# Residual graph network on a dense 4096-node adjacency, three aggregation passes

A Trainium2 kernel in raw Bass, and a series of changes to it. Each change is traced through the code, then its result is given.

The kernel makes three passes over a 4096 by 4096 adjacency matrix, with four trips per pass (one per 1024-row span) and 32 units per trip. The sync engine loads panels into four `raw` slots and the vector engine transposes them, two units ahead, into `turned`; the scalar, vector and Pool engines split values into `high` and `low` parts, and the tensor engine accumulates the products in PSUM. Pass 0 also multiplies untransposed blocks and sums degrees through `accum_out`; its projections go to `x2` and `p2`, are scaled by the inverse degrees, added to `x` and normalised again into `h_full`, `h_high` and `h_low`. Pass 1 produces `y_full`, `y_high` and `y_low` through the shared weight, bias and Silu, and pass 2 does the same with those, adds the result to `x2` and stores it. Counting semaphores order the engines, and each later pass begins with panels that the pass before it left in `raw`.

## The inputs

The reference program's inputs, by name, type and shape:

~~~text
x: float32 [4096, 128]
adj: float32 [4096, 4096]
L0_gnn_W_in: float32 [128, 128]
L0_gnn_W_out: float32 [128, 128]
L1_gnn_W: float32 [128, 128]
L1_gnn_b: float32 [128]
~~~

## The kernel

This version passes the check below.

~~~python
from contextlib import ExitStack
import concourse.bass as bass
from concourse import mybir
F32, F32R = mybir.dt.float32, mybir.dt.float32r
ACT = mybir.ActivationFunctionType
ALU = mybir.AluOpType
AX = mybir.AxisListType
N = 4096
D = 128
P = 128
NQ, R = 4, 32
SPAN = 1024
HALF = 512
ITERS = N // SPAN
NCX = SPAN // P
C = N // P
STRIPS = HALF // R
QCOLS = SPAN // NQ
PIECES = 2 * C // NCX
UPP = 4
UNITS = PIECES * UPP
PASS_UNITS = ITERS * UNITS
SLOTS = 4
TDEPTH = 4
ORDER = ((0, 1, 2, 3), (2, 3, 1, 0), (2, 0, 1, 3))
SLOT_OF = ((0, 2, 0, 2), (0, 2, 3, 1), (0, 1, 3, 2))
LEAD = 2
DVE_NORMS = (0, 4)
WHOLE = UNITS // 2
LOAD = 16 * NQ
EPS = 1e-5
def rows_of(ps, v):
    return v if ps == 1 else v * -1 + (ITERS - 1)
def half_of(ps, p):
    return 1 - p if ps == 1 else p
def block_at(ps, c):
    return NCX * ORDER[ps][c // NCX] + c % NCX
def blocks_after(u):
    return (u - 1,) * (u > 0) + (u,) * (u == UNITS - 1)
def gnn_kernel(nc, x, adj, w_in, w_out, w_sage, bias, out):
    ctx = ExitStack()
    with ctx:
        def sb(name, shape, dt=F32):
            return ctx.enter_context(nc.sbuf_tensor(name, shape, dt))
        def bank(name):
            return ctx.enter_context(nc.psum_tensor(name, [P, HALF], F32))
        def sem(name):
            return ctx.enter_context(nc.semaphore(name))
        raw = sb("raw", [P, SLOTS, STRIPS * QCOLS])
        turned = sb("turned", [P, TDEPTH, 2, HALF])
        high = sb("high", [P, 4, HALF], F32R)
        low = sb("low", [P, 4, HALF], F32R)
        h_full = sb("h_full", [P, C, D])
        h_high = sb("h_high", [P, C, D], F32R)
        h_low = sb("h_low", [P, C, D], F32R)
        y_full = sb("y_full", [P, C // 2, D])
        y_high = sb("y_high", [P, C // 2, D], F32R)
        y_low = sb("y_low", [P, C // 2, D], F32R)
        x2 = sb("x2", [P, C, D])
        p2 = sb("p2", [P, C, D])
        w_in_sb = sb("w_in_sb", [P, D])
        w_out_sb = sb("w_out_sb", [P, D])
        w_sage_sb = sb("w_sage_sb", [P, D])
        bias_low = sb("bias_low", [1, D], F32R)
        bias_parts = sb("bias_parts", [2, 4, D], F32R)
        ones = sb("ones", [2, P], F32R)
        row_part = sb("row_part", [P, ITERS * C])
        col_part = sb("col_part", [P, 2 * ITERS * C])
        stats = sb("stats", [P, NCX, 6])
        mean_var = sb("mean_var", [P, NCX, 2])
        var = sb("var", [P, 2, NCX])
        std = sb("std", [P, 2, NCX])
        inv_std = sb("inv_std", [P, 2, NCX])
        shift = sb("shift", [P, 2, NCX])
        deg = sb("deg", [P, 2, C])
        positive = sb("positive", [P, 2, C])
        inv_deg = sb("inv_deg", [P, 2, C])
        stage = y_full[:, :, :].rearrange("p (z c q) (t s) -> p z c (q t) s", z=2, c=NCX, t=4)
        nat_high = y_high[:, :, :].rearrange("p (two c) d -> p two (c d)", two=2)
        nat_low = y_low[:, :, :].rearrange("p (two c) d -> p two (c d)", two=2)
        x_rows = [x2, raw[:, 1, :].rearrange("p (c d) -> p c d", d=D)]
        small = p2[:, :, :].rearrange("p (z b) d -> p z (b d)", b=4)
        bias_row = p2[0:1, 0:4, :]
        late_stage = small[:, 2:4, :].rearrange("p z x -> p (z x)").rearrange(
            "p (c q s) -> p c q s", c=NCX, q=NQ)
        half_sum = [bank("half_sum0"), bank("half_sum1")]
        panel_sum = [bank("panel_sum0"), bank("panel_sum1")]
        project = [bank("project0"), bank("project1")]
        x_in = [sem(f"x_in{k}") for k in range(C // NCX)]
        w_loaded = sem("w_loaded")
        ones_set = sem("ones_set")
        bias_high_ready = sem("bias_high_ready")
        bias_low_ready = sem("bias_low_ready")
        bias_ready = sem("bias_ready")
        natural_in = [sem(f"natural_in{i}") for i in range(SLOTS)]
        nat_low_ready = sem("nat_low_ready")
        pool_nat_low_ready = sem("pool_nat_low_ready")
        slot_in = [sem(f"slot_in{i}") for i in range(SLOTS)]
        unit_turned = sem("unit_turned")
        high_ready = sem("high_ready")
        low_ready = sem("low_ready")
        pool_low_ready = sem("pool_low_ready")
        unit_used = sem("unit_used")
        natural_used = sem("natural_used")
        row_summed = sem("row_summed")
        half_staged = sem("half_staged")
        panel_staged = sem("panel_staged")
        project_done = sem("project_done")
        project_read = sem("project_read")
        dve_step = sem("dve_step")
        var_ready = sem("var_ready")
        std_ready = sem("std_ready")
        scale_ready = sem("scale_ready")
        h_written = sem("h_written")
        deg_ready = sem("deg_ready")
        x_added = sem("x_added")
        x_scaled = sem("x_scaled")
        p2_scaled = sem("p2_scaled")
        x2_ready = sem("x2_ready")
        h_high_ready = sem("h_high_ready")
        h_ready = sem("h_ready")
        y_high_ready = sem("y_high_ready")
        y_ready = sem("y_ready")
        swish_ready = sem("swish_ready")
        sum_ready = sem("sum_ready")
        stored = sem("stored")
        block = ctx.enter_context(nc.Block())
        def turned_slot(unit):
            return unit % TDEPTH
        def span_of(call):
            return ORDER[call // ITERS][call % ITERS]
        def loads_before(ps, v, e):
            if ps == 0:
                return v * (PIECES // 2) + e // 2
            return (ITERS * PIECES // 2 * (SLOT_OF[ps][e % SLOTS] % 2 == 0)
                    + ((ps - 1) * ITERS + v) * (PIECES // SLOTS) + e // SLOTS)
        def natural_block(b):
            return raw[:, 2 * (b // 4 % 2) + 1, SPAN * (b % 4):SPAN * (b % 4 + 1)]
        def split_free(ps, unit):
            return unit - 1 if ps == 0 else unit - 3
        def splits(ps, v, u):
            before = ps * PASS_UNITS + v * UNITS + u
            return before if ps == 0 or (ps == 1 and isinstance(v, int) and v == 0 and u < WHOLE) else before - WHOLE
        def splits_of_kind(ps, v, u):
            before = ps * (PASS_UNITS // 2) + v * (UNITS // 2) + u // 2
            return before if ps == 0 else before - WHOLE // 2
        def whole_unit(ps, v, u):
            return ps == 1 and isinstance(v, int) and v == 0 and u < WHOLE
        def wait_unless_none(eng, sem_, value):
            if not isinstance(value, int) or value > 0:
                eng.wait_ge(sem_, value)
        def load_x_spans(eng, at, spans):
            for k in spans:
                for q in range(NQ):
                    r0 = SPAN * k + QCOLS * q
                    eng.dma_start(x_rows[at][R * q:R * (q + 1), NCX * k:NCX * (k + 1), :],
                                  x[r0:r0 + QCOLS, :].rearrange("(c r) d -> r c d", r=R)).then_inc(x_in[k], 16)
        @block.sync
        def _(sp):
            def load_turned(ps, e, v):
                h, k, slot = half_of(ps, e // SLOTS), ORDER[ps][e % SLOTS], SLOT_OF[ps][e % SLOTS]
                for q in (1, 2, 3, 0):
                    src = adj[bass.ds(rows_of(ps, v) * SPAN + h * HALF, HALF), SPAN * k + QCOLS * q:SPAN * k + QCOLS * (q + 1)]
                    sp.dma_start(raw[R * q:R * (q + 1), slot, :].rearrange("p (g x) -> p g x", g=STRIPS),
                                 src.rearrange("(g s) x -> s g x", s=R)).then_inc(slot_in[slot], 16)
            def load_natural(i, v):
                e, part = divmod(i, 2)
                k, hh = divmod(e, 2)
                dst = raw[:, 2 * (e % 2) + 1, 2 * SPAN * part:2 * SPAN * (part + 1)]
                for q in (1, 2, 3, 0):
                    r0 = SPAN * k + QCOLS * q + P * hh + 2 * R * part
                    src = adj[r0:r0 + 2 * R, bass.ds(rows_of(0, v) * SPAN, SPAN)]
                    sp.dma_start(dst[R * q:R * (q + 1), :].rearrange("p (j x) -> p j x", j=2),
                                 src.rearrange("(j r) x -> r j x", r=R)).then_inc(natural_in[i % SLOTS], 16)
            def load_x(at, spans):
                load_x_spans(sp, at, spans)
            def pass0(v, first=None):
                for e in range(PIECES):
                    n = v * PIECES + e
                    if not isinstance(n, int) or n >= 2:
                        sp.wait_ge(unit_turned, (n - 1) * UPP)
                    load_turned(0, e, v)
                    for i in (2 * e, 2 * e + 1):
                        if first is not None and e == 0:
                            load_x(0, (2 + i,))
                        wait_unless_none(sp, natural_used, v * C + 2 * i - 6)
                        load_natural(i, v)
                    if first is not None and e == 0:
                        first()
            def store(v, g):
                sp.wait_ge(sum_ready, v * 2 + g + 1)
                k = rows_of(2, v)
                for q in range(NQ):
                    sp.dma_start(out[bass.ds(k * SPAN + QCOLS * q + P * g, P), :].rearrange("(j r) d -> r j d", r=R),
                                 x2[R * q:R * (q + 1), bass.ds(k * NCX + 4 * g, 4), :]).then_inc(stored, 16)
            def later_pass(ps, v, stores):
                for e in range(PIECES):
                    first = isinstance(v, int) and e < SLOTS
                    if first and (ps == 2 or e < 2):
                        slot = SLOT_OF[ps][e]
                        sp.wait_ge(slot_in[slot], LOAD * loads_before(ps, 0, e))
                        sp.sem_inc(slot_in[slot], LOAD)
                        continue
                    if first and e == 2:
                        sp.wait_ge(natural_used, ITERS * C - 4)
                        load_x(1, ORDER[1])
                        sp.wait_ge(natural_used, ITERS * C)
                    elif first:
                        sp.wait_ge(x_added, C)
                    else:
                        sp.wait_ge(unit_turned, ps * PASS_UNITS + v * UNITS + (e - 3) * UPP)
                    load_turned(ps, e, v)
                    if stores and e == 6:
                        store(v - 1, 0)
                        store(v - 1, 1)
            def load_weights():
                for dst, src in ((w_in_sb, w_in), (w_out_sb, w_out), (w_sage_sb, w_sage)):
                    sp.dma_start(dst[:, :], src).then_inc(w_loaded, 16)
                for j in range(4):
                    sp.dma_start(bias_row[:, j, :], bias.rearrange("(a d) -> a d", a=1)).then_inc(w_loaded, 16)
            load_x(0, (0, 1))
            pass0(0, load_weights)
            with sp.Fori(1, ITERS) as v:
                pass0(v)
            for ps in (1, 2):
                later_pass(ps, 0, False)
                with sp.Fori(1, ITERS) as v:
                    later_pass(ps, v, ps == 2)
            store(ITERS - 1, 0)
            store(ITERS - 1, 1)
            sp.wait_ge(stored, 2 * ITERS * LOAD)
        @block.vector
        def _(dve):
            steps = [0]
            def step(ins):
                steps[0] += 1
                ins.then_inc(dve_step, 1)
            def settle():
                dve.wait_ge(dve_step, steps[0])
            def turn(ps, v, u):
                unit = ps * PASS_UNITS + v * UNITS + u
                e, w = divmod(u, UPP)
                slot = SLOT_OF[ps][e % SLOTS]
                if w == 0:
                    dve.wait_ge(slot_in[slot], (loads_before(ps, v, e) + 1) * LOAD)
                wait_unless_none(dve, unit_used, unit - TDEPTH + 1)
                src = raw[:, slot, :].rearrange("p (g x) -> p g x", g=STRIPS)[:, :, 64 * w:64 * (w + 1)]
                dst = turned[:, turned_slot(u), :, :].rearrange("p c (g s) -> p g c s", s=R)
                nc.vector.transpose(dst, src).then_inc(unit_turned, 1)
            def split_low(ps, v, u):
                unit = ps * PASS_UNITS + v * UNITS + u
                dve.wait_ge(high_ready, splits(ps, v, u) + 1)
                wait_unless_none(dve, unit_used, split_free(ps, unit))
                t = turned[:, turned_slot(u), :, :]
                if ps == 0:
                    nc.vector.tensor_tensor(low[:, 0:2, :], t, high[:, 0:2, :].bitcast(F32),
                                            ALU.subtract).then_inc(low_ready, 1)
                else:
                    nc.vector.tensor_tensor(low[:, u % 4, :], t[:, 1, :], high[:, u % 4, :].bitcast(F32),
                                            ALU.subtract).then_inc(low_ready, 1)
            def stage_half(v, h):
                dve.wait_ge(unit_used, v * UNITS + (h + 1) * (UNITS // 2))
                if h == 0:
                    wait_unless_none(dve, project_done, v * 4)
                nc.vector.tensor_copy(stage[:, 0, :, 2 * h:2 * h + 2, :].rearrange("p c q s -> p q c s"),
                                      half_sum[h][:, :].rearrange("p (q c s) -> p q c s", q=2, s=R)
                                      ).then_inc(half_staged, 1)
            def keep_project(v, g):
                dve.wait_ge(project_done, v * 4 + g + 1)
                dst = (x2 if g < 2 else p2)[:, :, :].rearrange("p c d -> p (c d)")
                nc.vector.tensor_copy(dst[:, bass.ds(rows_of(0, v) * SPAN + (g % 2) * HALF, HALF)],
                                      project[g % 2][:, :]).then_inc(project_read, 1)
            def split_natural(v, b):
                dve.wait_ge(row_summed, v * C + b + 1)
                nc.vector.tensor_tensor(nat_low[:, b % 2, :], natural_block(b), nat_high[:, b % 2, :].bitcast(F32),
                                        ALU.subtract).then_inc(nat_low_ready, 1)
            def turn_ahead(ps, v, u):
                turn(ps, *((v, u) if u < UNITS else (v + 1, u - UNITS)))
            def pass0(v, prev, hooks={}):
                for u in range(UNITS):
                    turn_ahead(0, v, u + LEAD)
                    if u % 2 == 0:
                        split_low(0, v, u)
                    else:
                        split_natural(v, u - 1)
                    if prev is not None and u == 6:
                        stage_half(prev, 1)
                    if prev is not None and u in (12, 13, 16, 17):
                        keep_project(prev, {12: 0, 13: 1, 16: 2, 17: 3}[u])
                    if u == 20:
                        stage_half(v, 0)
                    if u in hooks:
                        hooks[u]()
            def moments(src, call):
                g, side = span_of(call), call % 2
                for j in range(NCX):
                    step(nc.vector.bn_stats(stats[:, j, :], src[:, NCX * g + j, :]))
                settle()
                for j in range(NCX):
                    step(nc.vector.bn_aggr(mean_var[:, j, :], stats[:, j, :]))
                settle()
                if call >= 2:
                    dve.wait_ge(h_written, call - 1)
                nc.vector.tensor_scalar(var[:, side, :], mean_var[:, :, 1], EPS, None, ALU.add).then_inc(var_ready, 1)
            def norm_scale(src, call):
                g, side = span_of(call), call % 2
                dve.wait_ge(std_ready, call + 1)
                step(nc.vector.reciprocal(inv_std[:, side, :], std[:, side, :]))
                settle()
                if call not in DVE_NORMS:
                    nc.vector.scalar_tensor_tensor(out=shift[:, side, :], in0=mean_var[:, :, 0], scalar=-1.0,
                                                   in1=inv_std[:, side, :], op0=ALU.mult, op1=ALU.mult
                                                   ).then_inc(scale_ready, 1)
                    return
                if call == ITERS:
                    dve.wait_ge(unit_used, PASS_UNITS)
                    dve.wait_ge(natural_used, ITERS * C)
                for j in range(NCX):
                    ins = nc.vector.tensor_scalar(h_full[:, NCX * g + j, :], src[:, NCX * g + j, :],
                                                  mean_var[:, j, 0:1], inv_std[:, side, j:j + 1],
                                                  ALU.subtract, ALU.mult)
                ins.then_inc(scale_ready, 1)
                dve.wait_ge(scale_ready, call + 1)
            def first_moments(g):
                dve.wait_ge(x_in[g], LOAD)
                moments(x_rows[0], g)
            def second_norm(i):
                g = span_of(ITERS + i)
                if i == 0:
                    blocks = range(NCX * g, NCX * (g + 1))
                    dve.wait_ge(x_in[g], 2 * LOAD)
                    for c in blocks:
                        nc.vector.scalar_tensor_tensor(out=x2[:, c, :], in0=x2[:, c, :], scalar=inv_deg[:, 0, c:c + 1],
                                                       in1=x_rows[1][:, c, :], op0=ALU.mult, op1=ALU.add
                                                       ).then_inc(x_added, 1)
                    dve.wait_ge(x_added, NCX)
                    for c in blocks:
                        step(nc.vector.scalar_tensor_tensor(out=x2[:, c, :], in0=p2[:, c, :],
                                                            scalar=inv_deg[:, 1, c:c + 1], in1=x2[:, c, :],
                                                            op0=ALU.mult, op1=ALU.add))
                    settle()
                else:
                    dve.wait_ge(x2_ready, i)
                moments(x2, ITERS + i)
                norm_scale(x2, ITERS + i)
            def split_bias():
                dve.wait_ge(bias_high_ready, 1)
                nc.vector.tensor_tensor(bias_low[:, :], bias_row[:, 0, :], bias_parts[0:1, 0, :].bitcast(F32),
                                        ALU.subtract).then_inc(bias_low_ready, 1)
            nc.vector.memset(ones[:, :].bitcast(F32), 1.0).then_inc(ones_set, 1)
            first_moments(0)
            norm_scale(x_rows[0], 0)
            first_moments(1)
            turn(0, 0, 0)
            turn(0, 0, 1)
            norm_scale(x_rows[0], 1)
            first_moments(2)
            def next_norm():
                norm_scale(x_rows[0], 2)
                first_moments(3)
            pass0(0, None, {0: next_norm, 2: lambda: norm_scale(x_rows[0], 3), 18: split_bias})
            with dve.Fori(1, ITERS) as v:
                pass0(v, v - 1)
            dve.wait_ge(row_summed, ITERS * C)
            dve.wait_ge(high_ready, PASS_UNITS)
            step(nc.vector.tensor_reduce(deg[:, 0, :], row_part[:, :].rearrange("p (v c) -> p c v", c=C),
                                         AX.X, ALU.add))
            step(nc.vector.tensor_reduce(deg[:, 1, :], col_part[:, :].rearrange("p (v c) -> p c v", c=C),
                                         AX.X, ALU.add))
            settle()
            step(nc.vector.tensor_scalar(positive[:, :, :], deg[:, :, :], 0.0, None, ALU.is_gt))
            settle()
            step(nc.vector.tensor_tensor(deg[:, :, :], deg[:, :, :], positive[:, :, :], ALU.mult))
            settle()
            step(nc.vector.tensor_tensor(deg[:, :, :], deg[:, :, :], positive[:, :, :], ALU.subtract))
            settle()
            step(nc.vector.tensor_scalar(deg[:, :, :], deg[:, :, :], 1.0, None, ALU.add))
            settle()
            nc.vector.reciprocal(inv_deg[:, :, :], deg[:, :, :]).then_inc(deg_ready, 1)
            dve.wait_ge(deg_ready, 1)
            second_norm(0)
            turn(1, 0, 2)
            turn(1, 0, 3)
            second_norm(1)
            def finish_y(v):
                for g in range(2):
                    dve.wait_ge(y_high_ready, v * 2 + g + 1)
                    nc.vector.tensor_tensor(y_low[:, bass.ds(v * 4 + 2 * g, 2), :],
                                            small[:, g, 0:2 * D].rearrange("p (c d) -> p c d", d=D),
                                            y_high[:, bass.ds(v * 4 + 2 * g, 2), :].bitcast(F32),
                                            ALU.subtract).then_inc(y_ready, 1)
            def finish_out(v):
                for g in range(2):
                    dve.wait_ge(swish_ready, v * 2 + g + 1)
                    place = x2[:, bass.ds(rows_of(2, v) * NCX + 4 * g, 4), :]
                    nc.vector.tensor_tensor(place, small[:, g, :].rearrange("p (c d) -> p c d", d=D), place,
                                            ALU.add).then_inc(sum_ready, 1)
            def later_pass(ps, v, finish, turned_before=LEAD, hooks={}, last=False):
                for u in range(UNITS):
                    if u % 2 == 0 and not whole_unit(ps, v, u):
                        split_low(ps, v, u)
                    if u + LEAD >= turned_before and not (last and u + LEAD >= UNITS):
                        turn_ahead(ps, v, u + LEAD)
                    if finish is not None and u == 10:
                        finish()
                    if u in hooks:
                        hooks[u]()
            later_pass(1, 0, None, turned_before=4, hooks={4: lambda: second_norm(2), 8: lambda: second_norm(3)})
            with dve.Fori(1, ITERS) as v:
                later_pass(1, v, lambda: finish_y(v - 1))
            later_pass(2, 0, lambda: finish_y(ITERS - 1))
            with dve.Fori(1, ITERS - 1) as v:
                later_pass(2, v, lambda: finish_out(v - 1))
            later_pass(2, ITERS - 1, lambda: finish_out(ITERS - 2), last=True)
            finish_out(ITERS - 1)
        @block.gpsimd
        def _(pool):
            def low_parts(ps, v, hooks={}):
                for u in range(1, UNITS, 2):
                    if u in hooks:
                        hooks[u]()
                    if whole_unit(ps, v, u):
                        continue
                    unit = ps * PASS_UNITS + v * UNITS + u
                    pool.wait_ge(high_ready, splits(ps, v, u) + 1)
                    wait_unless_none(pool, unit_used, split_free(ps, unit))
                    if ps == 0:
                        nc.gpsimd.tensor_tensor(low[:, 2:4, :], turned[:, turned_slot(u), :, :],
                                                high[:, 2:4, :].bitcast(F32), ALU.subtract).then_inc(pool_low_ready, 1)
                        pool.wait_ge(row_summed, v * C + u + 1)
                        nc.gpsimd.tensor_tensor(nat_low[:, u % 2, :], natural_block(u),
                                                nat_high[:, u % 2, :].bitcast(F32),
                                                ALU.subtract).then_inc(pool_nat_low_ready, 1)
                    else:
                        nc.gpsimd.tensor_tensor(low[:, u % 4, :], turned[:, turned_slot(u), 1, :],
                                                high[:, u % 4, :].bitcast(F32), ALU.subtract).then_inc(pool_low_ready, 1)
            def low_h(call):
                pool.wait_ge(h_high_ready, call + 1)
                group = slice(NCX * span_of(call), NCX * (span_of(call) + 1))
                nc.gpsimd.tensor_tensor(h_low[:, group, :], h_full[:, group, :], h_high[:, group, :].bitcast(F32),
                                        ALU.subtract).then_inc(h_ready, 1)
            def add_x(i):
                g = span_of(ITERS + i)
                pool.wait_ge(x_in[g], 2 * LOAD)
                if g == rows_of(0, ITERS - 1):
                    pool.wait_ge(project_read, 4 * ITERS - 2)
                for c in range(NCX * g, NCX * (g + 1)):
                    nc.gpsimd.tensor_scalar(x2[:, c, :], x2[:, c, :], inv_deg[:, 0, c:c + 1], 0.0,
                                            ALU.mult, ALU.add).then_inc(x_scaled, 1)
                pool.wait_ge(x_scaled, NCX * i)
                group = slice(NCX * g, NCX * (g + 1))
                nc.gpsimd.tensor_tensor(x2[:, group, :], x2[:, group, :], x_rows[1][:, group, :],
                                        ALU.add).then_inc(x_added, NCX)
                pool.wait_ge(x_added, NCX * (i + 1))
                pool.wait_ge(p2_scaled, i)
                nc.gpsimd.tensor_tensor(x2[:, group, :], x2[:, group, :], p2[:, group, :], ALU.add).then_inc(x2_ready, 1)
            low_h(0)
            low_parts(0, 0, {3: lambda: low_h(1), 5: lambda: low_h(2), 9: lambda: low_h(3)})
            with pool.Fori(1, ITERS) as v:
                low_parts(0, v)
            pool.wait_ge(deg_ready, 1)
            pool.wait_ge(x_added, NCX)
            for i in range(1, ITERS):
                add_x(i)
                if i >= 2:
                    low_h(ITERS + i - 2)
            low_h(2 * ITERS - 2)
            low_h(2 * ITERS - 1)
            for ps in (1, 2):
                low_parts(ps, 0)
                with pool.Fori(1, ITERS) as v:
                    low_parts(ps, v)
        @block.scalar
        def _(act):
            def split_high(ps, v, u):
                if whole_unit(ps, v, u):
                    return
                unit = ps * PASS_UNITS + v * UNITS + u
                act.wait_ge(unit_turned, unit + 1)
                wait_unless_none(act, unit_used, split_free(ps, unit))
                t = turned[:, turned_slot(u), :, :]
                if ps == 0:
                    h, c = divmod(2 * u, C)
                    for j in range(2):
                        ins = nc.scalar.activation(
                            high[:, 2 * (u % 2) + j, :], t[:, j, :], ACT.Copy,
                            accum_out=col_part[:, bass.ds(v * 2 * C + h * C + c + j, 1)])
                    ins.then_inc(high_ready, 1)
                else:
                    nc.scalar.activation(high[:, u % 4, :], t[:, 1, :], ACT.Copy).then_inc(high_ready, 1)
            def sum_rows(v, b):
                if b % 2 == 0:
                    act.wait_ge(natural_in[b // 2 % SLOTS], (v * (C // 2 // SLOTS) + b // 8 + 1) * LOAD)
                wait_unless_none(act, natural_used, v * C + b - 1)
                nc.scalar.activation(nat_high[:, b % 2, :], natural_block(b), ACT.Copy,
                                     accum_out=row_part[:, bass.ds(v * C + b, 1)]).then_inc(row_summed, 1)
            def stage_panel(v):
                act.wait_ge(natural_used, (v + 1) * C)
                for h in range(2):
                    nc.scalar.activation(stage[:, 1, :, 2 * h:2 * h + 2, :].rearrange("p c q s -> p q c s"),
                                         panel_sum[h][:, :].rearrange("p (q c s) -> p q c s", q=2, s=R),
                                         ACT.Copy).then_inc(panel_staged, 1)
            def take_root(call):
                act.wait_ge(var_ready, call + 1)
                nc.scalar.activation(std[:, call % 2, :], var[:, call % 2, :], ACT.Sqrt).then_inc(std_ready, 1)
            def write_h(call):
                g, side = span_of(call), call % 2
                src = x_rows[0] if call < ITERS else x2
                act.wait_ge(scale_ready, call + 1)
                group = slice(NCX * g, NCX * (g + 1))
                if call in DVE_NORMS:
                    nc.scalar.activation(h_full[:, group, :], h_full[:, group, :], ACT.Relu).then_inc(h_written, 1)
                else:
                    for j in range(NCX):
                        c = NCX * g + j
                        ins = nc.scalar.activation(h_full[:, c, :], src[:, c, :], ACT.Relu,
                                                   bias=shift[:, side, j:j + 1], scale=inv_std[:, side, j:j + 1])
                    ins.then_inc(h_written, 1)
                act.wait_ge(h_written, call + 1)
                nc.scalar.activation(h_high[:, group, :], h_full[:, group, :], ACT.Copy).then_inc(h_high_ready, 1)
            def pass0(v, prev, hooks={}):
                for u in range(UNITS):
                    split_high(0, v, u)
                    if prev is not None and u == 1:
                        stage_panel(prev)
                    for b in blocks_after(u):
                        sum_rows(v, b)
                    if u in hooks:
                        hooks[u]()
            def split_bias():
                act.wait_ge(w_loaded, 7 * 16)
                nc.scalar.activation(bias_parts[0:1, :, :], bias_row[:, :, :], ACT.Copy).then_inc(bias_high_ready, 1)
                act.wait_ge(bias_low_ready, 1)
                for j in range(4):
                    act.dma_start(bias_parts[1:2, j, :].bitcast(F32), bias_low[:, :].bitcast(F32)).then_inc(bias_ready, 16)
            def next_h(call):
                write_h(call)
                take_root(call + 1)
            take_root(0)
            next_h(0)
            pass0(0, None, {0: lambda: next_h(1), 1: lambda: next_h(2), 3: lambda: write_h(3), 18: split_bias})
            with act.Fori(1, ITERS) as v:
                pass0(v, v - 1)
            act.wait_ge(project_done, 4 * (ITERS - 1))
            act.wait_ge(unit_used, PASS_UNITS)
            nc.scalar.activation(stage[:, 0, :, 2:4, :].rearrange("p c q s -> p q c s"),
                                 half_sum[1][:, :].rearrange("p (q c s) -> p q c s", q=2, s=R),
                                 ACT.Copy).then_inc(half_staged, 1)
            stage_panel(ITERS - 1)
            def keep_last(z):
                for g in range(2):
                    act.wait_ge(project_done, 4 * (ITERS - 1) + 2 * z + g + 1)
                    dst = (x2, p2)[z][:, :, :].rearrange("p c d -> p (c d)")
                    first = rows_of(0, ITERS - 1) * SPAN + g * HALF
                    nc.scalar.activation(dst[:, first:first + HALF], project[g][:, :], ACT.Copy).then_inc(project_read, 1)
            def scale_p2(i):
                g = span_of(ITERS + i)
                if i == 1:
                    act.wait_ge(deg_ready, 1)
                if g == rows_of(0, ITERS - 1):
                    act.wait_ge(project_read, 4 * ITERS)
                for c in range(NCX * g, NCX * (g + 1)):
                    ins = nc.scalar.activation(p2[:, c, :], p2[:, c, :], ACT.Copy, scale=inv_deg[:, 1, c:c + 1])
                ins.then_inc(p2_scaled, 1)
            scale_p2(1)
            keep_last(0)
            take_root(ITERS)
            write_h(ITERS)
            keep_last(1)
            scale_p2(2)
            take_root(ITERS + 1)
            write_h(ITERS + 1)
            scale_p2(3)
            for call in (ITERS + 2, ITERS + 3):
                take_root(call)
                write_h(call)
            def stage_half(ps, v, p):
                h = half_of(ps, p)
                act.wait_ge(unit_used, (ps * ITERS + v) * UNITS + (p + 1) * (UNITS // 2))
                act.wait_ge(project_done, 4 * ITERS + ((ps - 1) * ITERS + v) * 2)
                nc.scalar.activation(late_stage[:, :, 2 * h:2 * h + 2, :].rearrange("p c q s -> p q c s"),
                                     half_sum[p][:, :].rearrange("p (q c s) -> p q c s", q=2, s=R),
                                     ACT.Copy).then_inc(half_staged, 1)
            def swish_y(v):
                for g in range(2):
                    act.wait_ge(project_done, 4 * ITERS + v * 2 + g + 1)
                    z = project[g][:, :].rearrange("p (b two d) -> p b two d", two=2, d=D)
                    nc.scalar.activation(y_full[:, bass.ds(v * 4 + 2 * g, 2), :], z[:, :, 0, :], ACT.Silu)
                    nc.scalar.activation(small[:, g, 0:2 * D].rearrange("p (c d) -> p c d", d=D), z[:, :, 1, :],
                                         ACT.Silu)
                    nc.scalar.activation(y_high[:, bass.ds(v * 4 + 2 * g, 2), :], z[:, :, 1, :],
                                         ACT.Silu).then_inc(y_high_ready, 1)
            def swish_out(v):
                for g in range(2):
                    act.wait_ge(project_done, 6 * ITERS + v * 2 + g + 1)
                    act.wait_ge(y_ready, 2 * ITERS)
                    nc.scalar.activation(small[:, g, :], project[g][:, :], ACT.Silu).then_inc(swish_ready, 1)
            def later_pass(ps, v, prev, swish):
                for u in range(UNITS):
                    split_high(ps, v, u)
                    if prev is not None and u == 3:
                        stage_half(prev[0], prev[1], 1)
                    if prev is not None and u == 8:
                        swish()
                    if u == 19:
                        stage_half(ps, v, 0)
            later_pass(1, 0, None, None)
            with act.Fori(1, ITERS) as v:
                later_pass(1, v, (1, v - 1), lambda: swish_y(v - 1))
            later_pass(2, 0, (1, ITERS - 1), lambda: swish_y(ITERS - 1))
            with act.Fori(1, ITERS) as v:
                later_pass(2, v, (2, v - 1), lambda: swish_out(v - 1))
            stage_half(2, ITERS - 1, 1)
            swish_out(ITERS - 1)
        @block.tensor
        def _(pe):
            def turned_unit(ps, v, u):
                unit = ps * PASS_UNITS + v * UNITS + u
                h, c = divmod(2 * u, C)
                if u % (UNITS // 2) == 0:
                    wait_unless_none(pe, half_staged, (ps * ITERS + v) * 2 + h - 1)
                acc = half_sum[h][:, :]
                blocks = [block_at(ps, c), block_at(ps, c + 1)]
                if whole_unit(ps, v, u):
                    pe.wait_ge(unit_turned, unit + 1)
                    for j in range(2):
                        ins = nc.tensor.matmul(acc, h_full[:, blocks[j], :], turned[:, turned_slot(u), j, :],
                                               start=c + j == 0, stop=c + j == C - 1)
                    return ins
                pe.wait_ge(high_ready, splits(ps, v, u) + 1)
                if ps == 0:
                    parts = [(h_high[:, blocks[j], :], h_low[:, blocks[j], :], 2 * (u % 2) + j) for j in range(2)]
                elif ps == 1:
                    parts = [(h_high[:, blocks[1], :], h_low[:, blocks[1], :], u % 4)]
                    nc.tensor.matmul(acc, h_full[:, blocks[0], :], turned[:, turned_slot(u), 0, :],
                                     start=c == 0, stop=False)
                else:
                    place = blocks[0] // 2
                    parts = [(y_high[:, place, :], y_low[:, place, :], u % 4)]
                    nc.tensor.matmul(acc, y_full[:, place, :], turned[:, turned_slot(u), 0, :],
                                     start=c == 0, stop=False)
                for hh, hl, s in parts:
                    nc.tensor.matmul(acc, hh, high[:, s, :], start=ps == 0 and c == 0 and s % 2 == 0, stop=False)
                    nc.tensor.matmul(acc, hl, high[:, s, :], start=False, stop=False)
                pe.wait_ge((low_ready, pool_low_ready)[u % 2], splits_of_kind(ps, v, u) + 1)
                for hh, hl, s in parts:
                    ins = nc.tensor.matmul(acc, hh, low[:, s, :], start=False,
                                           stop=c == C - 2 and s == parts[-1][2])
                return ins
            def natural(v, b):
                if b == 0:
                    wait_unless_none(pe, panel_staged, v * 2)
                halves = [(panel_sum[hh][:, :], slice(HALF * hh, HALF * (hh + 1))) for hh in range(2)]
                pe.wait_ge(row_summed, v * C + b + 1)
                for acc, half in halves:
                    nc.tensor.matmul(acc, h_high[:, b, :], nat_high[:, b % 2, half], start=b == 0, stop=False)
                for acc, half in halves:
                    nc.tensor.matmul(acc, h_low[:, b, :], nat_high[:, b % 2, half], start=False, stop=False)
                pe.wait_ge((nat_low_ready, pool_nat_low_ready)[b % 2], v * (C // 2) + b // 2 + 1)
                for acc, half in halves:
                    ins = nc.tensor.matmul(acc, h_high[:, b, :], nat_low[:, b % 2, half], start=False, stop=b == C - 1)
                ins.then_inc(natural_used, 1)
            def weights0(v, z):
                pe.wait_ge(half_staged, v * 2 + 2)
                pe.wait_ge(panel_staged, v * 2 + 2)
                for g in range(2):
                    if z == 1:
                        pe.wait_ge(project_read, v * 4 + g + 1)
                    for j in range(4):
                        ins = nc.tensor.matmul(project[g][:, D * j:D * (j + 1)],
                                               stage[:, z, 4 * g + j, :, :].rearrange("p q s -> p (q s)"),
                                               (w_in_sb if z == 0 else w_out_sb)[:, :], start=True, stop=True)
                    ins.then_inc(project_done, 1)
            def later_weights(ps, v):
                pe.wait_ge(half_staged, (ps * ITERS + v) * 2 + 2)
                for g in range(2):
                    pe.wait_ge(*((project_read, 4 * ITERS) if ps == 1 else (y_high_ready, 2 * ITERS)))
                    nc.tensor.matmul(project[g][:, :], ones[:, :], bias_parts[:, :, :].rearrange("p j d -> p (j d)"),
                                     start=True, stop=False)
                    for j in range(4):
                        ins = nc.tensor.matmul(project[g][:, D * j:D * (j + 1)],
                                               late_stage[:, 4 * g + j, :, :].rearrange("p q s -> p (q s)"),
                                               w_sage_sb[:, :], start=False, stop=j == 3)
                    ins.then_inc(project_done, 1)
            def pass0(v, prev):
                for u in range(UNITS):
                    if u < UNITS // 2 and isinstance(v, int) and u % 4 == 0:
                        pe.wait_ge(h_ready, u // 4 + 1)
                    ins = turned_unit(0, v, u)
                    ins.then_inc(unit_used, 1)
                    for b in blocks_after(u):
                        natural(v, b)
                    if prev is not None and u in (9, 13):
                        weights0(prev, (u - 9) // 4)
            pass0(0, None)
            pe.wait_ge(w_loaded, 7 * 16)
            pe.wait_ge(ones_set, 1)
            pe.wait_ge(bias_ready, 4 * 16)
            with pe.Fori(1, ITERS) as v:
                pass0(v, v - 1)
            def later_pass(ps, v, prev):
                for u in range(UNITS):
                    if whole_unit(ps, v, u) and u % 4 == 0:
                        pe.wait_ge(h_written, ITERS + u // 4 + 1)
                    if isinstance(v, int) and ps == 1 and v == 0 and u == WHOLE:
                        pe.wait_ge(h_ready, 2 * ITERS)
                    if isinstance(v, int) and ps == 2 and v == 0 and u < UNITS // 2 and u % 4 == 0:
                        pe.wait_ge(y_ready, 2 * (max(ORDER[2][:u // 4 + 1]) + 1))
                    ins = turned_unit(ps, v, u)
                    ins.then_inc(unit_used, 1)
                    if prev is not None and u == 4:
                        later_weights(*prev)
            weights0(ITERS - 1, 0)
            weights0(ITERS - 1, 1)
            later_pass(1, 0, None)
            with pe.Fori(1, ITERS) as v:
                later_pass(1, v, (1, v - 1))
            later_pass(2, 0, (1, ITERS - 1))
            with pe.Fori(1, ITERS) as v:
                later_pass(2, v, (2, v - 1))
            later_weights(2, ITERS - 1)
_INS = ["x", "adj", "L0_gnn_W_in", "L0_gnn_W_out", "L1_gnn_W", "L1_gnn_b"]
def kernel(**inputs):
    import numpy as _np
    import concourse.bacc as _bacc
    from concourse import mybir as _mybir
    from concourse.bass_utils import run_bass_kernel_spmd as _run
    nc = _bacc.Bacc("TRN2", target_bir_lowering=False, num_devices=1)
    arrays, args = {}, []
    for name in _INS:
        a = _np.ascontiguousarray(inputs[name])
        arrays[f"in_{name}_dram"] = a
        args.append(nc.dram_tensor(f"in_{name}_dram", a.shape, _mybir.dt.from_np(a.dtype), kind="ExternalInput").ap())
    args.append(nc.dram_tensor("out_0_dram", (4096, 128), _mybir.dt.float32, kind="ExternalOutput").ap())
    gnn_kernel(nc, *args)
    r = _run(nc, [arrays], core_ids=[0])
    return r.results[0]["out_0_dram"]
~~~

## The check

Each version is built for the chip and then run in the instruction-level simulator with its race detector on. The run must end, and the outputs must be finite and agree with the reference within bounds. A version can fail by a data race (a PSUM bank conflict among them), a semaphore race, a deadlock, NaN or inf, wrong values, a read of memory that it has not written, or a refusal by the build. The simulator fills memory that was never written with NaN and refuses most reads of bytes that still belong to an earlier tile.

## Change 1, to the kernel above

~~~diff
--- before.py
+++ after.py
@@ -115,8 +115,6 @@
         deg_ready = sem("deg_ready")
         x_added = sem("x_added")
         x_scaled = sem("x_scaled")
-        p2_scaled = sem("p2_scaled")
-        x2_ready = sem("x2_ready")
         h_high_ready = sem("h_high_ready")
         h_ready = sem("h_ready")
         y_high_ready = sem("y_high_ready")
@@ -326,21 +324,20 @@
                 moments(x_rows[0], g)
             def second_norm(i):
                 g = span_of(ITERS + i)
+                blocks = range(NCX * g, NCX * (g + 1))
                 if i == 0:
-                    blocks = range(NCX * g, NCX * (g + 1))
                     dve.wait_ge(x_in[g], 2 * LOAD)
                     for c in blocks:
                         nc.vector.scalar_tensor_tensor(out=x2[:, c, :], in0=x2[:, c, :], scalar=inv_deg[:, 0, c:c + 1],
                                                        in1=x_rows[1][:, c, :], op0=ALU.mult, op1=ALU.add
                                                        ).then_inc(x_added, 1)
-                    dve.wait_ge(x_added, NCX)
-                    for c in blocks:
-                        step(nc.vector.scalar_tensor_tensor(out=x2[:, c, :], in0=p2[:, c, :],
-                                                            scalar=inv_deg[:, 1, c:c + 1], in1=x2[:, c, :],
-                                                            op0=ALU.mult, op1=ALU.add))
-                    settle()
-                else:
-                    dve.wait_ge(x2_ready, i)
+                dve.wait_ge(x_added, NCX * (i + 1))
+                if g == rows_of(0, ITERS - 1):
+                    dve.wait_ge(project_read, 4 * ITERS)
+                for c in blocks:
+                    step(nc.vector.scalar_tensor_tensor(out=x2[:, c, :], in0=p2[:, c, :], scalar=inv_deg[:, 1, c:c + 1],
+                                                        in1=x2[:, c, :], op0=ALU.mult, op1=ALU.add))
+                settle()
                 moments(x2, ITERS + i)
                 norm_scale(x2, ITERS + i)
             def split_bias():
@@ -382,6 +379,9 @@
             turn(1, 0, 2)
             turn(1, 0, 3)
             second_norm(1)
+            def keep_last(z):
+                keep_project(ITERS - 1, 2 * z)
+                keep_project(ITERS - 1, 2 * z + 1)
             def finish_y(v):
                 for g in range(2):
                     dve.wait_ge(y_high_ready, v * 2 + g + 1)
@@ -405,7 +405,9 @@
                         finish()
                     if u in hooks:
                         hooks[u]()
-            later_pass(1, 0, None, turned_before=4, hooks={4: lambda: second_norm(2), 8: lambda: second_norm(3)})
+            later_pass(1, 0, None, turned_before=4, hooks={
+                3: lambda: keep_last(0), 4: lambda: second_norm(2), 5: lambda: keep_last(1),
+                8: lambda: second_norm(3)})
             with dve.Fori(1, ITERS) as v:
                 later_pass(1, v, lambda: finish_y(v - 1))
             later_pass(2, 0, lambda: finish_y(ITERS - 1))
@@ -451,9 +453,6 @@
                 group = slice(NCX * g, NCX * (g + 1))
                 nc.gpsimd.tensor_tensor(x2[:, group, :], x2[:, group, :], x_rows[1][:, group, :],
                                         ALU.add).then_inc(x_added, NCX)
-                pool.wait_ge(x_added, NCX * (i + 1))
-                pool.wait_ge(p2_scaled, i)
-                nc.gpsimd.tensor_tensor(x2[:, group, :], x2[:, group, :], p2[:, group, :], ALU.add).then_inc(x2_ready, 1)
             low_h(0)
             low_parts(0, 0, {3: lambda: low_h(1), 5: lambda: low_h(2), 9: lambda: low_h(3)})
             with pool.Fori(1, ITERS) as v:
@@ -541,37 +540,15 @@
             pass0(0, None, {0: lambda: next_h(1), 1: lambda: next_h(2), 3: lambda: write_h(3), 18: split_bias})
             with act.Fori(1, ITERS) as v:
                 pass0(v, v - 1)
+            take_root(ITERS)
+            write_h(ITERS)
             act.wait_ge(project_done, 4 * (ITERS - 1))
             act.wait_ge(unit_used, PASS_UNITS)
             nc.scalar.activation(stage[:, 0, :, 2:4, :].rearrange("p c q s -> p q c s"),
                                  half_sum[1][:, :].rearrange("p (q c s) -> p q c s", q=2, s=R),
                                  ACT.Copy).then_inc(half_staged, 1)
             stage_panel(ITERS - 1)
-            def keep_last(z):
-                for g in range(2):
-                    act.wait_ge(project_done, 4 * (ITERS - 1) + 2 * z + g + 1)
-                    dst = (x2, p2)[z][:, :, :].rearrange("p c d -> p (c d)")
-                    first = rows_of(0, ITERS - 1) * SPAN + g * HALF
-                    nc.scalar.activation(dst[:, first:first + HALF], project[g][:, :], ACT.Copy).then_inc(project_read, 1)
-            def scale_p2(i):
-                g = span_of(ITERS + i)
-                if i == 1:
-                    act.wait_ge(deg_ready, 1)
-                if g == rows_of(0, ITERS - 1):
-                    act.wait_ge(project_read, 4 * ITERS)
-                for c in range(NCX * g, NCX * (g + 1)):
-                    ins = nc.scalar.activation(p2[:, c, :], p2[:, c, :], ACT.Copy, scale=inv_deg[:, 1, c:c + 1])
-                ins.then_inc(p2_scaled, 1)
-            scale_p2(1)
-            keep_last(0)
-            take_root(ITERS)
-            write_h(ITERS)
-            keep_last(1)
-            scale_p2(2)
-            take_root(ITERS + 1)
-            write_h(ITERS + 1)
-            scale_p2(3)
-            for call in (ITERS + 2, ITERS + 3):
+            for call in range(ITERS + 1, 2 * ITERS):
                 take_root(call)
                 write_h(call)
             def stage_half(ps, v, p):
@@ -705,13 +682,13 @@
                     if isinstance(v, int) and ps == 1 and v == 0 and u == WHOLE:
                         pe.wait_ge(h_ready, 2 * ITERS)
                     if isinstance(v, int) and ps == 2 and v == 0 and u < UNITS // 2 and u % 4 == 0:
-                        pe.wait_ge(y_ready, 2 * (max(ORDER[2][:u // 4 + 1]) + 1))
+                        pe.wait_ge(y_ready, 2 * (u // 4 + 1))
                     ins = turned_unit(ps, v, u)
                     ins.then_inc(unit_used, 1)
                     if prev is not None and u == 4:
                         later_weights(*prev)
-            weights0(ITERS - 1, 0)
-            weights0(ITERS - 1, 1)
+                    if isinstance(v, int) and ps == 1 and v == 0 and u in (1, 3):
+                        weights0(ITERS - 1, u // 2)
             later_pass(1, 0, None)
             with pe.Fori(1, ITERS) as v:
                 later_pass(1, v, (1, v - 1))
~~~

This change moves the final pass-0 projections into pass 1, gives their PSUM copies and the scaled `p2` addition to the vector engine, and lowers an early pass-2 `y_ready` wait. Two things are to be checked: whether `keep_last`, `weights0` and `second_norm` can all proceed in their new order, and whether every `y_high` and `y_low` block is written before `turned_unit` reads it under `ORDER[2]`.

On the scalar queue `take_root(ITERS)` and `write_h(ITERS)` precede the staging. `second_norm(0)` works on span 2, skips the `project_read` test and gives `scale_ready` 5. Staging then brings `half_staged` and `panel_staged` to 8, and `take_root(5)` follows for `second_norm(1)`. The tensor engine uses units 0 and 1 of pass 1, and `weights0` with z = 0 takes `project_done` to 14. By hook 3 the vector engine has needed `unit_used` 130, those two units, so `keep_last(0)` gives `project_read` 14, which frees the second `weights0` and `add_x(3)`. `keep_last(1)` gives 16 at hook 5, ahead of `second_norm(3)` on span 0. The waits close no circle.

`ORDER[2]` begins with span 2, so units 0 to 3 read places 8 to 11 under `y_ready` >= 2. `turned_unit` first waits for `high_ready` >= 241, whose `split_high` waited for `unit_turned` 257, a transpose queued behind `finish_y(2)`. The Trainium skill's PSUM page makes scalar and vector queues strict FIFO, so spans 0 to 2 are written. Span 3 is read from unit 12, under `y_ready` >= 8, the count after `finish_y(3)`.

Verdict: it passes the check.

Result: the version passed the check.

## Change 2, on top of change 1

~~~diff
--- before.py
+++ after.py
@@ -22,8 +22,8 @@
 PASS_UNITS = ITERS * UNITS
 SLOTS = 4
 TDEPTH = 4
-ORDER = ((0, 1, 2, 3), (2, 3, 1, 0), (2, 0, 1, 3))
-SLOT_OF = ((0, 2, 0, 2), (0, 2, 3, 1), (0, 1, 3, 2))
+ORDER = ((0, 1, 2, 3), (2, 3, 1, 0), (0, 1, 2, 3))
+SLOT_OF = ((0, 2, 0, 2), (0, 2, 3, 1), (1, 3, 0, 2))
 LEAD = 2
 DVE_NORMS = (0, 4)
 WHOLE = UNITS // 2
~~~

This change makes pass 2 visit the column spans in ascending order and reassigns its slots to go with that order. Two things are to be checked: whether each `raw` slot named by `SLOT_OF[2]` holds, when pass 2 begins, the panel that `ORDER[2]` expects there, and whether `y_ready` at `2 * (u // 4 + 1)` covers the `y_full`, `y_high` and `y_low` blocks then read.

Pass 1 ends on rows span 3, half 0, with spans 2, 3, 1, 0 in slots 0, 2, 3, 1. Pass 2 starts on the same rows and half, and pairs spans 0, 1, 2, 3 with slots 1, 3, 0, 2, so every panel it names is where it looks. Units 0 and 1, however, are transposed ahead: at u = 30 and 31 of the last pass-1 trip `turn_ahead` calls `turn` with ps = 1 and v = 4, and the slot is `SLOT_OF[1][0]` = 0, which holds span 2. Its wait of 25 loads on `slot_in[0]` is met through `sp.sem_inc(slot_in[slot], LOAD)`, so nothing stops it. `turned` then holds blocks 16 to 19, while `block_at(2, c)` gives blocks 0 to 3, and the matmuls pair them with places 0 and 1 of the `y_*` buffers.

The `y_ready` values 2, 4, 6 and 8 match `finish_y(0)` to `finish_y(3)`, two increments each, so spans 0 to 3 are covered in order.

The first half sum of pass 2, rows 3072 to 3583, multiplies mismatched blocks and comes out finite and wrong.

Verdict: it gives wrong values.

Result: the version gave wrong values.

~~~text
output 0 (4096, 128): relative error 1.224e-01 (under 2e-2 is asked for); farthest at (3345, 20): 0.9692944288253784 for 30.321083068847656
~~~

## Change 3, on top of change 1

~~~diff
--- before.py
+++ after.py
@@ -338,8 +338,8 @@
                     step(nc.vector.scalar_tensor_tensor(out=x2[:, c, :], in0=p2[:, c, :], scalar=inv_deg[:, 1, c:c + 1],
                                                         in1=x2[:, c, :], op0=ALU.mult, op1=ALU.add))
                 settle()
-                moments(x2, ITERS + i)
-                norm_scale(x2, ITERS + i)
+                moments(x2, ITERS + g)
+                norm_scale(x2, ITERS + g)
             def split_bias():
                 dve.wait_ge(bias_high_ready, 1)
                 nc.vector.tensor_tensor(bias_low[:, :], bias_row[:, 0, :], bias_parts[0:1, 0, :].bitcast(F32),
@@ -392,7 +392,7 @@
             def finish_out(v):
                 for g in range(2):
                     dve.wait_ge(swish_ready, v * 2 + g + 1)
-                    place = x2[:, bass.ds(rows_of(2, v) * NCX + 4 * g, 4), :]
+                    place = x2[:, bass.ds(v * NCX + 4 * g, 4), :]
                     nc.vector.tensor_tensor(place, small[:, g, :].rearrange("p (c d) -> p c d", d=D), place,
                                             ALU.add).then_inc(sum_ready, 1)
             def later_pass(ps, v, finish, turned_before=LEAD, hooks={}, last=False):
@@ -438,13 +438,12 @@
                                                 high[:, u % 4, :].bitcast(F32), ALU.subtract).then_inc(pool_low_ready, 1)
             def low_h(call):
                 pool.wait_ge(h_high_ready, call + 1)
-                group = slice(NCX * span_of(call), NCX * (span_of(call) + 1))
+                group = slice(NCX * (call % ITERS), NCX * (call % ITERS + 1))
                 nc.gpsimd.tensor_tensor(h_low[:, group, :], h_full[:, group, :], h_high[:, group, :].bitcast(F32),
                                         ALU.subtract).then_inc(h_ready, 1)
-            def add_x(i):
-                g = span_of(ITERS + i)
+            def add_x(g):
                 pool.wait_ge(x_in[g], 2 * LOAD)
-                if g == rows_of(0, ITERS - 1):
+                if g == ITERS - 1:
                     pool.wait_ge(project_read, 4 * ITERS - 2)
                 for c in range(NCX * g, NCX * (g + 1)):
                     nc.gpsimd.tensor_scalar(x2[:, c, :], x2[:, c, :], inv_deg[:, 0, c:c + 1], 0.0,
@@ -682,7 +681,7 @@
                     if isinstance(v, int) and ps == 1 and v == 0 and u == WHOLE:
                         pe.wait_ge(h_ready, 2 * ITERS)
                     if isinstance(v, int) and ps == 2 and v == 0 and u < UNITS // 2 and u % 4 == 0:
-                        pe.wait_ge(y_ready, 2 * (u // 4 + 1))
+                        pe.wait_ge(y_ready, 2 * (max(ORDER[2][:u // 4 + 1]) + 1))
                     ins = turned_unit(ps, v, u)
                     ins.then_inc(unit_used, 1)
                     if prev is not None and u == 4:
~~~

This change re-indexes the second normalisation, `low_h`, `add_x` and `finish_out` by span or loop number, and makes a `y_ready` wait follow `ORDER[2]`. Two things are to be checked: whether the calls given to `moments` and `norm_scale` match the spans and counts of `take_root` and `write_h`, and whether `place` in `finish_out` names the rows that `swish_out` computed and `store` sends.

In `second_norm(0)` g is `ORDER[1][0]` = 2, so `moments` receives call 6, and its own `span_of(6)` is `ORDER[1][2]` = 1. The additions just made cover `x2` blocks 16 to 23, yet `bn_stats` now reads blocks 8 to 15. The Pool's `pool.wait_ge(x_added, NCX)` is released by the vector engine's own eight increments, and `add_x(1)`, now on span 1, scales those same blocks in place. The vector engine's wait on `x_added` here is for 8, all its own, so the reads and the Pool's writes of `x2` block 8 are unordered: a data race.

A circle lies just behind. `moments` next waits for `h_written` >= 5 with 4 given; `write_h(4)` would give the fifth, but `take_root(4)` ahead of it waits for `var_ready` >= 5, which follows the vector engine's wait. `bn_stats` stands before that wait, so the race is met first.

In `finish_out(0)`, `place` is blocks 0 to 7, while `swish_out(0)` and `store` concern `rows_of(2, 0)` = 3, blocks 24 to 31. That mismatch belongs to pass 2, far later.

Verdict: it fails with a data race.

Result: the version failed with a data race.

~~~text
RaceCondition: Single-core race (core 0)
READ(x2) without proper synchronization with prior op WRITE(x2) which is Pool instruction #139, but this READ is only synchronized with Pool instructions through #135.
Prior Instruction I-3218 :  PL TensorScalarPtr wait:S[x_in1]>=128 out=[dt.float32@x2_set+1024:[[4096, 128], [1, 128]]] in=[dt.float32@x2_set+1024:[[4096, 128], [1, 128]], dt.float32@inv_deg_set+8:[[64, 128], [1, 1]], 0] op0=AluOpType.mult reverse0=False op1=AluOpType.add reverse1=False apply_transpose=False is_tensor_scalar_addr=False is_scalar_tensor_tensor=False is_tensor_tensor_scan=False negate_second_output=False  update:S[x_scaled]++1
Current Instruction I-1983 : DVE BNStats wait:S[dve_step]>=82 out=[dt.float32@stats_set:[[48, 128], [1, 6]]] in=[dt.float32@x2_set+1024:[[4096, 128], [1, 128]]]  update:S[dve_step]++1
~~~
